# A change to a kernel

A Trainium2 kernel in Tile for eight cores. Each change is traced through the code before it is run; then its result is given, and at the end why.

## The inputs

From the reference program:

~~~python
kernel_name = 'mk_macaron_d2_jaxref_r8_441be5'
~~~

The reference program's inputs, by name, type and shape, before any split over the cores:

~~~text
L0_attn_x: bfloat16 [8, 512, 128]
L0_attn_qkv_weight: bfloat16 [384, 128]
L0_attn_qkv_weight_mask: bfloat16 [384, 128]
L0_attn_out_weight: bfloat16 [128, 128]
L0_attn_out_weight_mask: bfloat16 [128, 128]
L0_attn_out_bias: bfloat16 [128]
L0_attn_out_bias_mask: bfloat16 [128]
L0_ffn_W_base: bfloat16 [128, 128]
L0_ffn_b_base: bfloat16 [128]
L0_ffn_Wd1: bfloat16 [8, 128, 32]
L0_ffn_bd1: bfloat16 [8, 32]
L0_ffn_Wd2: bfloat16 [8, 32, 128]
L0_ffn_bd2: bfloat16 [8, 128]
L0_ffn_Wa_down: bfloat16 [8, 128, 64]
L0_ffn_ba_down: bfloat16 [8, 64]
L0_ffn_Wa_up: bfloat16 [8, 64, 128]
L0_ffn_ba_up: bfloat16 [8, 128]
L1_attn_conv_kernel: bfloat16 [3, 1, 128]
L1_attn_A_log: bfloat16 [128, 16]
L1_attn_W_bc: bfloat16 [128, 32]
L1_attn_b_bc: bfloat16 [32]
L1_attn_Dcoeff: bfloat16 [128]
L1_attn_W_dt: bfloat16 [128, 64]
L1_attn_b_dt: bfloat16 [64]
L1_attn_W_dtp: bfloat16 [64, 128]
L1_attn_b_dtp: bfloat16 [128]
L1_ffn_gate_w: bfloat16 [128, 8]
L1_ffn_bias: bfloat16 [8]
L1_ffn_up_w: bfloat16 [8, 128, 512]
L1_ffn_up_b: bfloat16 [8, 512]
L1_ffn_down_w: bfloat16 [8, 512, 128]
L1_ffn_down_b: bfloat16 [8, 128]
L1_ffn_sw_up: bfloat16 [128, 512]
L1_ffn_sb_up: bfloat16 [512]
L1_ffn_sw_down: bfloat16 [512, 128]
L1_ffn_sb_down: bfloat16 [128]
~~~

## The kernel

This version passes the check below. Parts that the changes do not touch are left out, as marked.

~~~python
from contextlib import ExitStack
import numpy as np
import ml_dtypes
import concourse.bass as bass
from concourse import mybir
F32 = mybir.dt.float32
BF = mybir.dt.bfloat16
I32 = mybir.dt.int32
U32 = mybir.dt.uint32
A = mybir.AluOpType
AF = mybir.ActivationFunctionType
X = mybir.AxisListType.X
EPS = 1e-5
SCALE = 128.0 ** -0.5
DEN_LO, DEN_HI = 1e-18, 1e22
def input_shard_spec():
    return {"L0_attn_x": (("core_a", "core_b", "hbm"), None, None)}
def _consts():
    p = np.arange(128)
    ident = np.eye(128, dtype=np.float32)
    qmask = (((p[:, None] // 8) % 4) == np.arange(4)[None, :]).astype(np.float32)
    hmask = ((p[:, None] // 8) == np.arange(16)[None, :]).astype(np.float32)
    esum = ((p[:, None] // 32) == np.arange(4)[None, :]).astype(np.float32)
    order = np.tile(-np.arange(8, dtype=np.float32)[None, :] / 16, (128, 1))
    pack = np.tile(np.array([[1, 8, 64, 512, 0, 0, 0, 0]], np.float32), (128, 1))
# ... lines 26 to 37 left out
def kernel(tc, ins, outs):
    nc = tc.nc
    V, S, G, T, SY = nc.vector, nc.scalar, nc.gpsimd, nc.tensor, nc.sync
# ... lines 41 to 50 left out
    ):
        P = {}
        def psum(stack, tag, nbig, nacc, nsmall):
            P["big"] = stack.enter_context(tc.psum_pool(name="pb" + tag, bufs=nbig))
            P["acc"] = stack.enter_context(tc.psum_pool(name="pa" + tag, bufs=nacc))
            P["small"] = stack.enter_context(tc.psum_pool(name="ps" + tag, bufs=nsmall))
        def big(dt=F32):
            return P["big"].tile([128, 1024], dt, name="big")
        def accum(shape=(128, 512), dt=F32):
            return P["acc"].tile(list(shape), dt, name="accum")
        def small(shape=(128, 512), dt=F32):
            return P["small"].tile(list(shape), dt, name="small")
        first = ExitStack()
        psum(first, "1", 3, 1, 1)
        def row(ap):
            return ap.rearrange("(o d) -> o d", o=1)
        vra = cp.tile([32, 128], BF, name="vra")
        V.memset(vra[:], 0.0)
        wz = cp.tile([128, 128], BF, name="wz")
        V.memset(wz[:], 0.0)
        epsc = cp.tile([128, 1], F32, name="epsc")
        V.memset(epsc[:], EPS)
        xb = cp.tile([128, 2, 2, 128], BF, name="xb")
        xin = ins[L0A + "x"][0].rearrange("(h p s) d -> p h s d", h=2, s=2)
        cb = cp.tile([128, 2568], BF, name="cb")
        S.preload_act_table_set("natural_log_exp_and_others")
        SY.dma_start(out=xb[:], in_=xin)
        S.dma_start(out=cb[:, 0:520], in_=cb_d[:, 0:520])
# ... lines 79 to 81 left out
        Wd2 = cp.tile([128, 2, 128], BF, name="Wd2")
        S.dma_start(out=Wd2[:], in_=ins[L0F + "Wd2"].rearrange("(g e) h d -> (e h) g d", g=2))
        vrb = cp.tile([32, 128], BF, name="vrb")
        Wd1 = cp.tile([128, 8, 32], BF, name="Wd1")
# ... lines 86 to 89 left out
        cf = cp.tile([128, 44], F32, name="cf")
        S.dma_start(out=cf[:], in_=cf_d[:, :])
        qmask, hmask, esum, order, pack = cf[:, 0:4], cf[:, 4:20], cf[:, 20:24], cf[0:1, 24:32], cf[0:1, 32:40]
        nesum = cf[:, 40:44]
        Wbase = cp.tile([128, 128], BF, name="Wbase")
        SY.dma_start(out=Wbase[:], in_=ins[L0F + "W_base"][:, :])
        Wad = cp.tile([128, 8, 64], BF, name="Wad")
        SY.dma_start(out=Wad[:], in_=ins[L0F + "Wa_down"].rearrange("e d r -> d e r"))
        Wau = cp.tile([65, 8, 128], BF, name="Wau")
        SY.dma_start(out=Wau[0:64, :, :], in_=ins[L0F + "Wa_up"].rearrange("e r o -> r e o"))
        SY.dma_start(out=Wau[64:65, :, :], in_=ins[L0F + "ba_up"].rearrange("(o e) d -> o e d", o=1))
        hb = cp.tile([128, 128], BF, name="hb")
        SY.dma_start(out=hb[:], in_=ins[L0F + "b_base"][:].partition_broadcast(128))
        wq = cp.tile([128, 4, 128], BF, name="wq")
        wqm = cp.tile([128, 4, 128], BF, name="wqm")
# ... lines 105 to 108 left out
        ob = cp.tile([128, 2, 128], BF, name="ob")
        SY.dma_start(out=ob[:, 0, :], in_=ins[L0A + "out_bias"][:].partition_broadcast(128))
        SY.dma_start(out=ob[:, 1, :], in_=ins[L0A + "out_bias_mask"][:].partition_broadcast(128))
        gw = cp.tile([128, 8], BF, name="gw")
        SY.dma_start(out=gw[:], in_=ins[L1F + "gate_w"][:, :])
        gwr = cp.tile([128, 8], BF, name="gwr")
        SY.dma_start(out=gwr[:], in_=ins[L1F + "gate_w"][0, :].partition_broadcast(128))
        gb = cp.tile([1, 8], BF, name="gb")
        SY.dma_start(out=gb[:], in_=row(ins[L1F + "bias"]))
        upw = cp.tile([128, 9, 512], BF, name="upw")
        r0 = cp.tile([128, 9, 512], BF, name="r0")
        dnw = cp.tile([128, 9, 512], BF, name="dnw")
        dnb = cp.tile([128, 128], BF, name="dnb")
# ... lines 122 to 132 left out
        alog = cp.tile([128, 16], BF, name="alog")
        SY.dma_start(out=alog[:], in_=ins[L1A + "A_log"][:, :])
        wbc = cp.tile([128, 32], BF, name="wbc")
        SY.dma_start(out=wbc[:], in_=ins[L1A + "W_bc"][:, :])
        wdt = cp.tile([128, 64], BF, name="wdt")
        SY.dma_start(out=wdt[:], in_=ins[L1A + "W_dt"][:, :])
        wdtp = cp.tile([64, 128], BF, name="wdtp")
# ... lines 140 to 150 left out
        onesf = cp.tile([128, 1], F32, name="onesf")
        V.memset(onesf[:], 1.0)
        nhalf = cp.tile([128, 4], F32, name="nhalf")
        V.memset(nhalf[:], -0.5)
        aT = cp.tile([65, 512], BF, name="aT")
        xa = [cp.tile([128, 2, 128], F32, name=f"xa{h}") for h in range(2)]
        xc = [cp.tile([128, 2, 128], F32, name=f"xc{h}") for h in range(2)]
        def vecprep(vr, name):
            pv = small((128, 32), BF)
            T.transpose(pv[:], vr[:], ident[0:32, 0:32])
            vec = cp.tile([128, 32], F32, name=name)
            V.tensor_copy(out=vec[:], in_=pv[:])
            return vec
        V.memset(aT[64:65, :], 1.0)
        W2T = cp.tile([128, 2, 128], BF, name="W2T")
        W2n = cp.tile([128, 2, 128], BF, name="W2n")
        Ghi = cp.tile([128, 2, 128], BF, name="Ghi")
        Glo = cp.tile([128, 2, 128], BF, name="Glo")
        cbl = cp.tile([128, 2], F32, name="cbl")
        b2 = cp.tile([128, 8], F32, name="b2")
        sq = cp.tile([128, 8], F32, name="sq")
        nlen = cp.tile([128, 1], F32, name="nlen")
        V.memset(nlen[:], -512.0)
        gm = cp.tile([128, 2, 128], F32, name="gm")
        bb = cp.tile([128, 8], BF, name="bb")
        cbm = cp.tile([128, 2, 4], F32, name="cbm")
        def warm(n, where=big):
            if n > 0:
                pt = where()
                for _ in range(n):
                    T.matmul(pt[:, 0:512].rearrange("p (a c) -> p a c", a=4), lhsT=wz[:], rhs=wz[:].unsqueeze(1).to_broadcast([128, 4, 128]), start=True, stop=True)
        def prep_g():
            pw = small((128, 256), BF)
            for g in range(2):
                T.transpose(pw[:, g * 128:(g + 1) * 128], Wd2[:, g, :], ident)
            pwv = pw[:].rearrange("p (g c) -> p g c", g=2)
            V.tensor_copy(out=W2T[:], in_=pwv)
            V.tensor_scalar(out=W2n[:], in0=W2T[:], scalar1=-2.0, scalar2=None, op0=A.mult)
            return None
        def prep_gg():
            pg = big()
            for g in range(2):
                T.matmul(pg[:, g * 128:(g + 1) * 128], lhsT=W2T[:, g, :], rhs=W2T[:, g, :], start=(g == 0), stop=(g == 1), skip_group_check=True)
            return pg
        def prep_h(pg):
            V.tensor_tensor(out=gm[:], in0=pg[:, 0:256].rearrange("p (g c) -> p g c", g=2), in1=blk.unsqueeze(1).to_broadcast([128, 2, 128]), op=A.mult)
            S.copy(out=Ghi[:], in_=gm[:])
        def prep_s():
            V.tensor_copy(out=bb[:], in_=P["bd2c"])
            pb = small((128, 8))
            for g in range(2):
                T.matmul(pb[:, g * 4:g * 4 + 4], lhsT=W2T[:, g, :], rhs=bb[:, 4 * g:4 * g + 4], start=(g == 0), stop=(g == 1), skip_group_check=True)
            V.tensor_scalar(out=b2[:], in0=P["bd2c"], scalar1=2.0, scalar2=None, op0=A.mult)
            V.tensor_tensor(out=sq[:], in0=P["bd2c"], in1=P["bd2c"], op=A.mult)
            V.scalar_tensor_tensor(out=cbm[:], in0=pb[:].rearrange("p (g c) -> p g c", g=2), scalar=2.0,
                                   in1=esum.unsqueeze(1).to_broadcast([128, 2, 4]), op0=A.mult, op1=A.mult)
            V.reduce_sum(out=cbl[:], in_=cbm[:], axis=X)
        WT = cp.tile([128, 4, 128], BF, name="WT")
        gwt = cp.tile([128, 4, 128], BF, name="gwt")
        def prep_bt():
            pw = big(BF)
            for c in range(4):
                T.transpose(pw[:, c * 128:(c + 1) * 128], gwt[:, c, :], ident)
            S.copy(out=WT[:].rearrange("p c o -> p (c o)"), in_=pw[:, 0:512])
        def prep_b():
            for c in range(4):
                V.scalar_tensor_tensor(out=gwt[:, c, :], in0=wqm[:, c, :], scalar=0.0, in1=wq[:, c, :], op0=A.is_gt, op1=A.mult)
            V.scalar_tensor_tensor(out=ob[:, 0, :], in0=ob[:, 1, :], scalar=0.0, in1=ob[:, 0, :], op0=A.is_gt, op1=A.mult)
        wpad = cp.tile([128, 4, 128], BF, name="wpad")
        cdiag = cp.tile([128, 4, 128], BF, name="cdiag")
        Wc = cp.tile([128, 128], BF, name="Wc")
        bc = cp.tile([128, 1], F32, name="bc")
        wrep = cp.tile([128, 2, 16, 8], BF, name="wrep")
        asel = cp.tile([128, 16, 16, 8], BF, name="asel")
        bcrep = cp.tile([128, 2], F32, name="bcrep")
        def prep_c():
            G.memset(wpad[:], 0.0)
            G.memset(wpad[:, :, 8:9], 1.0)
            V.tensor_tensor(out=gw[:], in0=gw[:], in1=gwr[:], op=A.subtract)
            V.tensor_copy(out=gw[0:1, :], in_=gb[:])
        def prep_up(es):
            for e in es:
                V.tensor_tensor(out=upw[:, e, :], in0=upw[:, e, :], in1=r0[:, e, :], op=A.subtract)
                G.tensor_copy(out=upw[0:1, e, :], in_=r0[0:1, e, :])
        def prep_vec():
            vb = P["vb"] = vecprep(vrb, "vecb")
            convk = vb[:, 0:3]
            for k in range(3):
                V.tensor_scalar(out=cdiag[:, k, :], in0=ident, scalar1=convk[:, k:k + 1], scalar2=None, op0=A.mult)
            V.tensor_scalar(out=cdiag[:, 3, :], in0=ident, scalar1=vb[:, 4:5], scalar2=None, op0=A.mult)
            bbc = cp.tile([32, 1], BF, name="bbc")
            V.tensor_copy(out=bbc[:], in_=vb[0:32, 6:7])
            bdt = P["bdt"] = cp.tile([64, 1], BF, name="bdt")
            V.tensor_copy(out=bdt[:], in_=vb[0:64, 5:6])
            P["bbc"] = bbc
        def prep_rep():
            bbc = P["bbc"]
            prp = small((128, 2))
            for a in range(2):
                T.matmul(prp[:, a:a + 1], lhsT=rep[:, a, :], rhs=bbc[:], start=True, stop=True)
            V.tensor_copy(out=bcrep[:], in_=prp[:])
        def prep_dt():
            pw2 = small((128, 128), BF)
            T.transpose(pw2[0:64, 0:128], wdt[:], ident)
            wdtT = cp.tile([64, 128], BF, name="wdtT")
            V.tensor_copy(out=wdtT[:], in_=pw2[0:64, 0:128])
            P["wdtT"] = wdtT
        def prep_wc():
            wdtT, bdt, vb = P["wdtT"], P["bdt"], P["vb"]
            pw3 = small((128, 132))
            T.matmul(pw3[:, 0:128], lhsT=wdtT[:], rhs=wdtp[:], start=True, stop=False, skip_group_check=True)
            T.matmul(pw3[:, 128:129], lhsT=wdtp[:], rhs=bdt[:], start=False, stop=True, skip_group_check=True)
            V.tensor_copy(out=Wc[:], in_=pw3[:, 0:128])
            V.tensor_tensor(out=bc[:], in0=vb[:, 3:4], in1=pw3[:, 128:129], op=A.add)
        def prep_sel():
            G.tensor_copy(out=wrep[:], in_=wbc[:].rearrange("p (a n) -> p a n", a=2).unsqueeze(3).to_broadcast([128, 2, 16, 8]))
            nega = cp.tile([128, 16], F32, name="nega")
            S.activation(out=nega[:], in_=alog[:], func=AF.Exp)
            V.tensor_scalar(out=nega[:], in0=nega[:], scalar1=-1.0, scalar2=None, op0=A.mult)
            for g in range(16):
                G.tensor_tensor(out=asel[:, g, :, :], in0=esel[:, g, :].rearrange("p (n d) -> p n d", d=8),
                                in1=nega[:].unsqueeze(2).to_broadcast([128, 16, 8]), op=A.mult)
        H = (slice(0, 256), slice(256, 512))
        ACTE, PEE, DVEE = mybir.EngineType.Activation, mybir.EngineType.PE, mybir.EngineType.DVE
        xn1 = [cp.tile([128, 2, 128], BF, name=f"xn1{h}") for h in range(2)]
        for t_ in xn1:
            G.memset(t_[:, :, 0:1], 1.0)
        def layernorm(src, one=None, act=False, between=None):
            mv, rs = ln_stats(src, act)
            if between is not None:
                between()
            return ln_apply(src, mv, rs, one)
        def ln_stats(src, act=False):
            st = wp.tile([128, 2, 6], F32, name="st")
            mv = wp.tile([128, 2, 2], F32, name="mv")
            ve = wp.tile([128, 2], F32, name="ve")
            rs = wp.tile([128, 2], F32, name="rs")
# ... lines 288 to 298 left out
        def ln_apply(src, mv, rs, one=None):
            xn = wp.tile([128, 2, 128], BF, name="xn") if one is None else xn1[one]
            lo = 0 if one is None else 1
            for t in range(2):
                V.tensor_scalar(out=xn[:, t, lo:128], in0=src[:, t, lo:128], scalar1=mv[:, t, 0:1], scalar2=rs[:, t:t + 1],
                                op0=A.subtract, op1=A.mult)
            return xn
        def xpose(xn, wide=False):
            p = big(BF) if wide else small((128, 256), BF)
            for t in range(2):
                T.transpose(p[:, t * 128:(t + 1) * 128], xn[:, t, :], ident)
            return p[:, 0:256]
        def bias_add(x, b):
            G.tensor_tensor(out=x[:], in0=x[:], in1=b.unsqueeze(1).to_broadcast([128, 2, 128]), op=A.add)
        class L0:
            def __init__(self, x, dst):
                self.x, self.dst = x, dst
                self.xT = [w1.tile([128, 256], BF, name=f"lxT{h}") for h in range(2)]
                self.hT = [[w1.tile([128, 256], BF, name=f"lhT{h}{g}") for g in range(2)] for h in range(2)]
                self.sx = [w1.tile([128, 1], F32, name=f"lsx{h}") for h in range(2)]
                self.ls = [w1.tile([128, 2], F32, name=f"lls{h}") for h in range(2)]
            def norm(self, h, lnsrc=None, act=True):
                xn = layernorm(self.x[h] if lnsrc is None else lnsrc, act=act)
                bias_add(self.x[h], hb[:])
                return xn
            def hidden(self, h, xn, wide=True):
                xT = self.xT[h]
                p = xpose(xn, wide)
                V.tensor_scalar(out=xT[:], in0=p, scalar1=1.0, scalar2=0.0, op0=A.mult, op1=A.add, accum_out=self.sx[h][:])
# ... lines 328 to 343 left out
            def loss(self, h, wide=True):
                for g in range(2):
                    self.loss_g(h, g, big() if wide and (g == 0 or h == 1) else small())
            def loss_g(self, h, g, pr):
                xT, hT = self.xT[h], self.hT[h][g]
                sl = slice(0, 256)
                T.matmul(pr[:, sl], lhsT=W2n[:, g, :], rhs=xT[:], start=True, stop=False)
                T.matmul(pr[:, sl], lhsT=Ghi[:, g, :], rhs=hT[:], start=False, stop=False)
                T.matmul(pr[:, sl], lhsT=Glo[:, g, :], rhs=hT[:], start=False, stop=True)
                junk = wp.tile([128, 256], BF, name="junk")
                V.scalar_tensor_tensor(out=junk[:], in0=pr[:, sl], scalar=cbl[:, g:g + 1], in1=hT[:], op0=A.add, op1=A.mult,
                                       accum_out=self.ls[h][:, g:g + 1])
            def front(self, h, lnsrc=None, act=True):
                xn = self.norm(h, lnsrc, act)
                self.hidden(h, xn)
                self.hidden_mm(h, act)
                self.loss(h)
            def tail(self, after=lambda h: None, wait=lambda: None, fill=lambda: None, late=lambda: None):
# ... lines 362 to 367 left out
                mx = wp.tile([1, 8], F32, name="mx")
                ix = wp.tile([1, 8], U32, name="ix")
# ... lines 370 to 398 left out
        qm = cp.tile([128, 4, 512], BF, name="qm")
        kT = cp.tile([128, 512], BF, name="kT")
        kz = cp.tile([128, 4, 512], BF, name="kz")
        G.memset(kz[:], 0.0)
        va = cp.tile([128, 4, 16, 9], BF, name="va")
        ot = cp.tile([128, 4, 128], BF, name="ot")
        okc = cp.tile([128, 2], F32, name="okc")
        def at_kz(h, g, src, copy):
            copy(out=kz[32 * g:32 * g + 32, g, H[h]], in_=src[32 * g:32 * g + 32, :])
        def at_qm(h, m, pq):
            V.tensor_scalar(out=qm[:, m, H[h]], in0=pq, scalar1=qmask[:, m:m + 1], scalar2=None, op0=A.mult)
        def at_v(h, xT, pvv):
            for t in range(2):
                sl = slice(t * 128, (t + 1) * 128)
                T.matmul(pvv[:, sl], lhsT=xT[:, sl], rhs=WT[:, 2, :], start=True, stop=True)
            V.tensor_copy(out=va[:, 2 * h:2 * h + 2, :, 0:8], in_=pvv[:].rearrange("p (t h d) -> p t h d", t=2, d=8))
        def at_xT(h, xn, wide):
            bias_add(xa[h], ob[:, 0, :])
            p = xpose(xn, wide)
            xT = wp.tile([128, 256], BF, name="axT")
            V.tensor_copy(out=xT[:], in_=p)
            return xT
        def at_exp(hooks):
            steps = [(ih, jp, m, gp) for ih in range(2) for jp in range(2) for m in range(4) for gp in range(2)]
            n = len(steps) // 2
            def qk(i):
                ih, jp, m, gp = steps[i]
                pst = big()
                for jb in range(2):
                    for u in range(2):
                        j = jp * 256 + jb * 128
                        T.matmul(pst[:, u * 512 + jb * 256:u * 512 + jb * 256 + 256], lhsT=kz[:, 2 * gp + u, j:j + 128], rhs=qm[:, m, H[ih]],
                                 start=True, stop=True)
                return pst
            psts = [qk(i) for i in range(3)]
            hooks[-1]()
            for i, (ih, jp, m, gp) in enumerate(steps):
                if i % n == 0:
                    po = accum((128, 2, 144))
                pe = wp.tile([128, 2, 2, 256], BF, name="pe", bufs=3)
# ... lines 439 to 452 left out
        def at_norm(k, po):
            pv4 = po[:].rearrange("p b (h c) -> p b h c", c=9)
            den = pv4[:, :, :, 8]
            rc = wp.tile([128, 2, 16], F32, name="rc")
            V.reciprocal(out=rc[:], in_=den)
            for b in range(2):
                V.tensor_tensor(out=ot[:, 2 * k + b, :].rearrange("p (h d) -> p h d", d=8), in0=pv4[:, b, :, 0:8],
                                in1=rc[:, b, :].unsqueeze(2).to_broadcast([128, 16, 8]), op=A.mult)
            ge = wp.tile([128, 2, 16], F32, name="ge")
            V.tensor_scalar(out=ge[:], in0=den, scalar1=DEN_LO, scalar2=None, op0=A.is_ge)
            ok = wp.tile([128, 2, 16], F32, name="ok")
            V.scalar_tensor_tensor(out=ok[:], in0=den, scalar=DEN_HI, in1=ge[:], op0=A.is_le, op1=A.mult, accum_out=okc[:, k:k + 1])
        def at_flip(k, wide=True):
            p = xpose(ot[:, 2 * k:2 * k + 2, :], wide)
            oT = wp.tile([128, 256], BF, name="oT")
            V.tensor_copy(out=oT[:], in_=p)
            return oT
        def at_proj(k, oT):
            pp = small((128, 256))
            for t in range(2):
                sl = slice(t * 128, (t + 1) * 128)
                T.matmul(pp[:, sl], lhsT=oT[:, sl], rhs=WT[:, 3, :], start=True, stop=True)
            for t in range(2):
                V.tensor_tensor(out=xc[k][:, t, :], in0=pp[:, t * 128:(t + 1) * 128], in1=xa[k][:, t, :], op=A.add)
        def at_true_max():
            qa = w1.tile([128, 512], BF, name="qa")
            V.tensor_tensor(out=qa[:], in0=qm[:, 0, :], in1=qm[:, 1, :], op=A.add)
            V.tensor_tensor(out=qa[:], in0=qa[:], in1=qm[:, 2, :], op=A.add)
            V.tensor_tensor(out=qa[:], in0=qa[:], in1=qm[:, 3, :], op=A.add)
            with tc.For_i(0, 16) as h:
                qz = w1.tile([128, 512], BF, name="qz")
                V.tensor_scalar(out=qz[:], in0=qa[:], scalar1=hmask[:, bass.ds(h, 1)], scalar2=None, op0=A.mult)
                for ib in range(4):
                    s2 = big()
                    T.matmul(s2[:, 0:512], lhsT=qz[:, ib * 128:(ib + 1) * 128], rhs=kT[:], start=True, stop=True)
                    nm = wp.tile([128, 1], F32, name="nm")
                    V.reduce_max(out=nm[:], in_=s2[:, 0:512], axis=X)
                    V.tensor_scalar(out=nm[:], in0=nm[:], scalar1=-SCALE, scalar2=None, op0=A.mult)
                    p2 = wp.tile([128, 512], BF, name="p2")
                    dn = wp.tile([128, 1], F32, name="dn")
# ... lines 493 to 496 left out
                    p2t = wp.tile([128, 512], BF, name="p2t")
# ... lines 498 to 506 left out
        class MoE:
            def __init__(self, x, dst):
                self.x, self.dst = x, dst
                self.xT = [w1.tile([128, 256], BF, name=f"mxT{h}") for h in range(2)]
                self.acc = [w1.tile([128, 2, 128], F32, name=f"macc{h}") for h in range(2)]
                self.wv = [w1.tile([128, 2, 8], F32, name=f"mwv{h}") for h in range(2)]
                self.mk = [w1.tile([128, 2, 8], F32, name=f"mmk{h}") for h in range(2)]
            def norm(self, h, act=False, between=None):
                return layernorm(self.x[h], h, act, between)
            def flip(self, h, xn):
                p = xpose(xn)
                V.tensor_copy(out=self.xT[h][:], in_=p)
            def clear(self):
                for a in self.acc:
                    G.memset(a[:], 0.0)
            def gate(self, h):
                pz = self.gate_mm(h)
                for f in self.mask(h, pz):
                    f()
                return self.score(pz)
            def gate_mm(self, h):
                pz = small((128, 2, 8))
                for t in range(2):
                    T.matmul(pz[:, t, :], lhsT=self.xT[h][:, t * 128:(t + 1) * 128], rhs=gw[:], start=True, stop=True)
                return pz
            def score(self, pz):
                sg = wp.tile([128, 2, 8], F32, name="sg")
                S.activation(out=sg[:], in_=pz[:], func=AF.Tanh, scale=0.5)
                return sg
            def mask(self, h, pz):
                m8 = wp.tile([128, 2, 8], F32, name="m8")
                return [lambda t=t: V.max(out=m8[:, t, :], in_=pz[:, t, :]) for t in range(2)] + [
                    lambda: V.tensor_tensor(out=self.mk[h][:], in0=pz[:], in1=m8[:, :, 1:2].to_broadcast([128, 2, 8]), op=A.is_ge)]
            def weigh(self, h, sg):
                for f in self.weigh_ops(h, sg):
                    f()
            def weigh_ops(self, h, sg):
                wv = self.wv[h]
                sm = wp.tile([128, 2], F32, name="sm")
                return [
                    lambda: V.scalar_tensor_tensor(out=wv[:], in0=sg[:], scalar=1.0, in1=self.mk[h][:], op0=A.add, op1=A.mult),
                    lambda: V.reduce_sum(out=sm[:], in_=wv[:], axis=X),
                    lambda: V.tensor_scalar(out=sm[:], in0=sm[:], scalar1=2e-6, scalar2=None, op0=A.add),
                    lambda: V.reciprocal(out=sm[:], in_=sm[:]),
                    lambda: (V.tensor_tensor(out=wv[:], in0=wv[:], in1=sm[:].unsqueeze(2).to_broadcast([128, 2, 8]), op=A.mult),
                             G.tensor_copy(out=wpad[:, 2 * h:2 * h + 2, 0:8], in_=wv[:])),
                ]
            def tokens(self, halves):
                pcn = small((1, 8))
                n = len(halves) * 2
                for i, (h, t) in enumerate((h, t) for h in halves for t in range(2)):
                    T.matmul(pcn[:], lhsT=onesf[:], rhs=self.mk[h][:, t, :], start=(i == 0), stop=(i == n - 1))
                return pcn
            def rank(self, pcn, prior=None):
                for f in self.rank_ops(pcn, prior):
                    f()
            def rank_ops(self, pcn, prior=None):
                key = w1.tile([1, 8], F32, name="keyd" if prior is None else "keyf")
                kx = w1.tile([1, 8], F32, name="kx")
                ix = w1.tile([1, 8], U32, name="kix")
                both = wp.tile([1, 16], F32, name="both")
                pk = w1.tile([1, 1], F32, name="pkf")
                pki = w1.tile([1, 1], I32, name="pki")
                self.key, self.kx, self.ix, self.pk = key, kx, ix, pki
                def keys():
                    if prior is None:
                        V.tensor_tensor(out=key[:], in0=pcn[:], in1=order, op=A.add)
                    else:
                        V.scalar_tensor_tensor(out=key[:], in0=prior[:], scalar=2.0 ** -10, in1=pcn[:], op0=A.mult, op1=A.add)
                return [
                    keys,
# ... lines 578 to 584 left out
            def leaders(self, engines):
                val = nc.values_load(self.pk[0:1, 0:1], engines=engines, min_val=0, max_val=9 * 4096 - 1,
                                     skip_runtime_bounds_check_because="eight experts at most, three bits per index")
                return val, [(val >> (3 * k)) & 7 for k in range(4)]
            def up(self, e, h, amid=None, parts=1):
                shared = isinstance(e, int)
                h2 = wp.tile([128, 4, 256], BF, name="h2s", bufs=2) if shared else wp.tile([128, 4, 256], BF, name="h2", bufs=4)
                pu = big()
                for c in range(4):
                    T.matmul(pu[:, c * 256:(c + 1) * 256], lhsT=upf[:, c * 128:c * 128 + 8 * 512 + 128][:, bass.ds(e * 512, 128)],
                             rhs=self.xT[h][:], start=True, stop=True)
                    if c == 1 and amid is not None:
                        amid()
                w = 256 // parts
                for k in range(parts):
                    S.activation(out=h2[:, :, k * w:k * w + w], in_=pu[:].rearrange("p (c i) -> p c i", c=4)[:, :, k * w:k * w + w], func=AF.Gelu)
                return h2
            def down_t(self, e, h2, pd, t):
                sl = slice(t * 128, (t + 1) * 128)
                for c in range(4):
                    T.matmul(pd[:, sl], lhsT=h2[:, c, sl], rhs=dnf[:, c * 128:c * 128 + 8 * 512 + 128][:, bass.ds(e * 512, 128)],
                             start=(c == 0), stop=(c == 3), skip_group_check=True)
            def final_split(self, h):
                acc, ma = self.acc[h], wp.tile([128, 2], F32, name="ma")
                return [lambda t=t: V.tensor_reduce(out=ma[:, t:t + 1], in_=acc[:, t, :], axis=X, op=A.max, apply_absolute_value=True) for t in range(2)] + self.scale_ops(h, ma)
            def down(self, e, h2, pd, first=True):
                for t in range(2):
                    sl = slice(t * 128, (t + 1) * 128)
                    for c in range(4):
                        T.matmul(pd[:, sl], lhsT=h2[:, c, sl], rhs=dnf[:, c * 128:c * 128 + 8 * 512 + 128][:, bass.ds(e * 512, 128)],
                                 start=(first and c == 0 and t == 0), stop=(c == 3), skip_group_check=True)
            def shared_up(self, h):
                return self.up(8, h)
            def shared_bias(self, h, where=small, act=False):
                pw = where((128, 256), BF)
                for t in range(2):
                    T.transpose(pw[:, t * 128:(t + 1) * 128], wpad[:, 2 * h + t, :], ident)
                wT = wp.tile([128, 256], BF, name="wT")
                (S.copy if act else V.tensor_copy)(out=wT[:], in_=pw[:])
                return wT
            def shared_end(self, h, pd, wT, init=True, act=False, held=False):
                for t in range(2):
                    sl = slice(t * 128, (t + 1) * 128)
                    T.matmul(pd[:, sl], lhsT=wT[:, sl], rhs=dnb[:], start=False, stop=True, skip_group_check=True)
                acc = self.acc[h][:].rearrange("p t d -> p (t d)")
                if held:
                    return lambda: S.copy(out=acc, in_=pd[:])
                if init:
                    (S.copy if act else V.tensor_copy)(out=acc, in_=pd[:])
                else:
                    V.tensor_tensor(out=acc, in0=pd[:], in1=acc, op=A.add)
            def index(self, k):
                return nc.values_load(self.ix[0:1, k:k + 1], engines=[PEE, DVEE], min_val=0, max_val=7,
                                      skip_runtime_bounds_check_because="max_index over eight values is in 0..7")
            def slot(self, e, h, init=False):
                h2 = self.up(e, h)
                pd = accum((128, 256))
                self.down(e, h2, pd)
                return lambda: self.combine(e, h, pd, init)
            def combine(self, e, h, pd, init):
                for f in self.combine_ops(e, h, pd, init):
                    f()
            def combine_ops(self, e, h, pd, init=False):
                return [lambda t=t: self.combine_t(e, h, pd, init, t) for t in range(2)]
            def combine_t(self, e, h, pd, init, t):
                wvf = self.wv[h][:].rearrange("p t e -> p (t e)")
                acc = self.acc[h]
                sl = slice(t * 128, (t + 1) * 128)
                w = wvf[:, 8 * t:8 * t + 8][:, bass.ds(e, 1)]
                if init:
                    V.tensor_scalar(out=acc[:, t, :], in0=pd[:, sl], scalar1=w, scalar2=None, op0=A.mult)
                else:
                    V.scalar_tensor_tensor(out=acc[:, t, :], in0=pd[:, sl], scalar=w, in1=acc[:, t, :], op0=A.mult, op1=A.add)
            def rest(self, halves, more4, more6, after=lambda: None):
                with tc.If(more4, preferred_fallthrough_block=False):
                    for k in (4, 5):
                        e = self.index(k)
                        for h in halves:
                            self.slot(e, h)()
                    with tc.If(more6(), preferred_fallthrough_block=False):
                        for k in (6, 7):
                            e = self.index(k)
                            for h in halves:
                                self.slot(e, h)()
                    after()
            def final(self, h):
                for f in self.final_ops(h):
                    f()
            def final_ops(self, h):
                ma = wp.tile([128, 2], F32, name="ma")
                return [lambda: V.tensor_reduce(out=ma[:], in_=self.acc[h][:], axis=X, op=A.max, apply_absolute_value=True)] + self.scale_ops(h, ma)
            def scale_ops(self, h, ma):
                acc = self.acc[h]
                return [
                    lambda: V.tensor_scalar(out=ma[:], in0=ma[:], scalar1=2.0, scalar2=2e-5, op0=A.mult, op1=A.add),
                    lambda: V.reciprocal(out=ma[:], in_=ma[:]),
                ] + [lambda t=t: V.scalar_tensor_tensor(out=self.dst[h][:, t, :], in0=acc[:, t, :], scalar=ma[:, t:t + 1], in1=self.x[h][:, t, :],
                                                        op0=A.mult, op1=A.add) for t in range(2)]
        xp = cp.tile([128, 514], BF, name="xp")
        u2 = cp.tile([128, 512], BF, name="u2")
        dt = cp.tile([128, 512], BF, name="dtb")
        v = cp.tile([128, 512], BF, name="v")
        Br = cp.tile([128, 512], BF, name="Br")
        Cr = cp.tile([128, 512], BF, name="Cr")
        LEN, BEG = (255, 256), (0, 256)
        al = cp.tile([128, 16, 258], F32, name="al")
        be = cp.tile([128, 16, 258], BF, name="be")
        vg = cp.tile([128, 16, 256], BF, name="vg")
        hs0 = cp.tile([128, 16, 258], BF, name="hs0")
# ... lines 694 to 697 left out
        chs = cp.tile([128, 16, 512], BF, name="chs")
        def mb_in(h, p, act=False):
            (S.copy if act else V.tensor_copy)(out=xp[:, 1 + 256 * h:257 + 256 * h].rearrange("d (p s) -> d s p", s=2), in_=p.rearrange("d (s p) -> d s p", s=2))
        def mb_conv(a, b):
            n = b - a
            pc = small()
            for k in range(3):
                T.matmul(pc[:, 0:n], lhsT=cdiag[:, k, :], rhs=xp[:, a + k:b + k], start=(k == 0), stop=(k == 2))
            th = wp.tile([128, 257], F32, name="th")
            S.activation(out=th[:, 0:n], in_=pc[:, 0:n], func=AF.Exp, scale=-1.0)
            S.activation(out=th[:, 0:n], in_=th[:, 0:n], func=AF.Ln, bias=1.0)
            S.activation(out=th[:, 0:n], in_=th[:, 0:n], func=AF.Exp, scale=-1.0)
            return pc, th
        def mb_dt(a, b, pc, th):
            n = b - a
            V.tensor_tensor(out=u2[:, a:b], in0=th[:, 0:n], in1=pc[:, 0:n], op=A.mult)
            pd = small()
            T.matmul(pd[:, 0:n], lhsT=Wc[:], rhs=u2[:, a:b], start=True, stop=True)
            et = wp.tile([128, 257], F32, name="et")
            S.activation(out=et[:, 0:n], in_=pd[:, 0:n], func=AF.Exp, bias=bc[:])
            S.activation(out=dt[:, a:b], in_=et[:, 0:n], func=AF.Ln, bias=1.0)
        def mb_bc(a, b):
            n = b - a
            pbc, pcc = accum(), small()
            for k, p in enumerate((pbc, pcc)):
                T.matmul(p[:, 0:n], lhsT=lhs(wrep, k), rhs=u2[:, a:b], start=True, stop=True)
            return pbc, pcc
        def mb_c(a, b, pcc):
            S.activation(out=Cr[:, a:b], in_=pcc[:, 0:b - a], func=AF.Identity, bias=bcrep[:, 1:2])
        def mb_v(a, b, pbc):
            V.tensor_tensor(out=v[:, a:b], in0=dt[:, a:b], in1=xp[:, 1 + a:1 + b], op=A.mult)
            V.tensor_scalar(out=Br[:, a:b], in0=pbc[:, 0:b - a], scalar1=bcrep[:, 0:1], scalar2=None, op0=A.add)
        def lhs(w, g):
            return w[:, g, :, :].rearrange("p n d -> p (n d)")
        def mb_alpha(q, c, apart=False):
            n, a = LEN[c], BEG[c]
            b = a + n
            if apart:
                pa, pv = accum()[:], small()[:]
            else:
                pg = big()
                pa, pv = pg[:, 0:512], pg[:, 512:1024]
            for k in range(2):
                T.matmul(pa[:, k * 256:k * 256 + n], lhsT=lhs(asel, 2 * q + k), rhs=dt[:, a:b], start=True, stop=True)
            for k in range(2):
                T.matmul(pv[:, k * 256:k * 256 + n], lhsT=esel[:, 2 * q + k, :], rhs=v[:, a:b], start=True, stop=True)
            S.activation(out=al[:, 2 * q:2 * q + 2, 2:2 + n], in_=pa.rearrange("p (k l) -> p k l", k=2)[:, :, 0:n], func=AF.Exp)
            S.copy(out=vg[:, 2 * q:2 * q + 2, 0:n], in_=pv.rearrange("p (k l) -> p k l", k=2)[:, :, 0:n])
        def mb_be(q, c, eng=None):
            n, a = LEN[c], BEG[c]
            (eng or V).tensor_tensor(out=be[:, 2 * q:2 * q + 2, 2:2 + n], in0=vg[:, 2 * q:2 * q + 2, 0:n],
                            in1=Br[:, a:a + n].unsqueeze(1).to_broadcast([128, 2, n]), op=A.mult)
        def mb_scan(q, c, eng=None):
            n, a = LEN[c], BEG[c]
            if c == 0:
                hs = hs0[:, 2 * q:2 * q + 2, :]
            else:
                hst = wp.tile([128, 2, 258], BF, name="hs", bufs=3)
                hs = hst[:]
            flat = lambda ap: ap.rearrange("p k l -> p (k l)")
            V.tensor_tensor_scan(out=flat(hs), data0=flat(al[:, 2 * q:2 * q + 2, :]), data1=flat(be[:, 2 * q:2 * q + 2, :]),
                                 initial=0.0, op0=A.mult, op1=A.add)
            (eng or G).tensor_tensor(out=chs[:, 2 * q:2 * q + 2, a:a + n], in0=hs[:, :, 2:2 + n],
                                     in1=Cr[:, a:a + n].unsqueeze(1).to_broadcast([128, 2, n]), op=A.mult)
        def mb_mid_alpha():
            pg = small((128, 32))
            for g in range(16):
                T.matmul(pg[:, g:g + 1], lhsT=lhs(asel, g), rhs=dt[:, 255:256], start=True, stop=True)
            for g in range(16):
                T.matmul(pg[:, 16 + g:17 + g], lhsT=esel[:, g, :], rhs=v[:, 255:256], start=True, stop=True)
            alm = wp.tile([128, 16], F32, name="alm")
            S.activation(out=alm[:], in_=pg[:, 0:16], func=AF.Exp)
            return alm, pg
        def mb_mid(alm, pg):
            bem = wp.tile([128, 16], F32, name="bem")
            h255 = be[:, :, 1]
            return [
                lambda: V.tensor_tensor(out=bem[:], in0=pg[:, 16:32], in1=Br[:, 255:256].to_broadcast([128, 16]), op=A.mult),
                lambda: V.tensor_tensor(out=alm[:], in0=alm[:], in1=hs0[:, :, 256], op=A.mult),
                lambda: V.tensor_tensor(out=h255, in0=alm[:], in1=bem[:], op=A.add),
                lambda: V.tensor_tensor(out=chs[:, :, 255], in0=h255, in1=Cr[:, 255:256].to_broadcast([128, 16]), op=A.mult),
            ]
        def mb_y(h, py, lo=0, hi=16):
            if lo == 0:
                for t in range(2):
                    T.matmul(py[:, t * 128:(t + 1) * 128], lhsT=xp[:, 1 + 256 * h:257 + 256 * h].rearrange("d (p s) -> d s p", s=2)[:, t, :],
                             rhs=cdiag[:, 3, :], start=(t == 0), stop=False, skip_group_check=True)
            for g in range(lo, hi):
                for t in range(2):
                    T.matmul(py[:, t * 128 + g * 8:t * 128 + g * 8 + 8], lhsT=chs[:, g, H[h]].rearrange("c (p s) -> c s p", s=2)[:, t, :], rhs=sel8,
                             start=False, stop=(g == 15 and t == 1), skip_group_check=True)
            return py
        def mb_add(h, py):
            for t in range(2):
                V.tensor_tensor(out=xc[h][:, t, :], in0=py[:, t * 128:(t + 1) * 128], in1=xa[h][:, t, :], op=A.add)
        ev = [cp.tile([128, 8, 256], BF, name=f"ev{h}") for h in range(2)]
        def share(cc, h):
            return cc.remote_dma_broadcast_einops(ev[h][:], xo[h][:].rearrange("p t d -> p (t d)"), remote_sem=cc.sems[0], repeat="R p f -> S p R f")
        def store(h):
            SY.dma_start(out=out[:, H[h], :].rearrange("r (p s) d -> p r (s d)", s=2), in_=ev[h][:])
        EXPLN, GELU = "natural_log_exp_and_others", "gelu_and_others"
        M = lambda *e: tc.manual_schedule(engines=set(e))
# ... lines 800 to 802 left out
        G.tensor_scalar(out=hb[:], in0=hb[:], scalar1=0.5, scalar2=None, op0=A.mult)
        for h in range(2):
            G.tensor_tensor(out=xa[h][:], in0=xb[:, h, :, :], in1=hb[:].unsqueeze(1).to_broadcast([128, 2, 128]), op=A.add)
        fa, fc = L0(xa, xa), L0(xc, xa)
        fr = []
        with M(ACTE, PEE, DVEE):
# ... lines 809 to 818 left out
            fa.hidden_mm(0, 2)
            xns.append(ln_apply(xb[:, 1, :, :], *lns[1]))
            fa.hidden(1, xns[1])
            V.tensor_tensor(out=Glo[:], in0=gm[:], in1=Ghi[:], op=A.subtract)
# ... lines 823 to 826 left out
            fa.loss(1)
            fa.tail(lambda h: fr.append(ln_stats(xa[h], act=True)), lambda: (prep_b(), warm(2)), lambda: warm(1), prep_bt)
            warm(8)
            xT = at_xT(0, ln_apply(xa[0], *fr[0]), True)
# ... lines 831 to 834 left out
            pk, pq = pk[:, 0:256], pq[:, 0:256]
            at_kz(0, 0, pk, S.copy)
            at_qm(0, 0, pq)
            at_kz(0, 1, pk, S.copy)
            S.copy(out=kT[:, H[0]], in_=pk)
            for g in (2, 3):
                at_kz(0, g, kT[:, H[0]], G.tensor_copy)
            at_qm(0, 1, pq)
            at_v(0, xT, small((128, 256)))
            xn = ln_apply(xa[1], *fr[1])
            at_qm(0, 2, pq)
            at_qm(0, 3, pq)
        def front1a():
            fr.append(at_xT(1, xn, False))
        def front1b():
            pkq = small()
            for c in (1, 0):
                T.matmul(pkq[:, 256 - 256 * c:512 - 256 * c], lhsT=WT[:, c, :], rhs=fr[2][:], start=True, stop=True)
            V.tensor_copy(out=kT[:, H[1]], in_=pkq[:, 0:256])
            for g in range(4):
                at_kz(1, g, kT[:, H[1]], G.tensor_copy)
            for m in range(4):
                at_qm(1, m, pkq[:, 256:512])
        st8 = {}
        with M(ACTE, PEE):
            at_exp({
# ... lines 861 to 870 left out
                17: lambda: st8.update(oT=at_flip(0, False)),
                18: lambda: (at_proj(0, st8["oT"]), st8.update(xn=fc.norm(0, act=False))),
                23: lambda: fc.hidden(0, st8["xn"], wide=False),
                24: lambda: fc.hidden_mm(0, act=False, wide=False),
                26: lambda: fc.loss_g(0, 0, small()),
                28: lambda: fc.loss_g(0, 1, small()),
            })
        with M(ACTE, PEE, DVEE):
# ... lines 879 to 885 left out
            oki = wp.tile([1, 1], I32, name="oki")
            okj = wp.tile([1, 2], F32, name="okj")
            V.tensor_scalar(out=okj[:], in0=pok[:], scalar1=1.0, scalar2=0.0, op0=A.mult, op1=A.add, accum_out=oki[:])
            warm(8)
            xn = ln_apply(xc[1], *ln1)
            bias_add(xc[1], hb[:])
            fc.hidden(1, xn)
            warm(2)
            fc.hidden_mm(1)
# ... lines 895 to 905 left out
        xo = [w1.tile([128, 2, 128], BF, name=f"xo{h}") for h in range(2)]
        md, mf = MoE(xa, xa), MoE(xc, xo)
        md.clear()
        with M(ACTE, PEE, DVEE):
            lns = []
            fc.tail(lambda h: lns.append(ln_stats(xa[h], act=True)), lambda: warm(2, small), lambda: warm(2, small), lambda: warm(7, small))
            xns = [ln_apply(xa[h], *lns[h], one=h) for h in range(2)]
            S.preload_act_table_set(GELU)
# ... lines 914 to 918 left out
            def second():
                pz.append(md.gate_mm(1))
                for f in md.mask(1, pz[1]):
                    f()
                sgs.append(md.score(pz[0]))
            h2s = [md.up(8, 0, second)]
            sgs.append(md.score(pz[1]))
            md.rank(md.tokens([0, 1]))
            h2s.append(md.up(8, 1))
            pds = small((128, 256))
            md.down(8, h2s[0], pds)
            for h in range(2):
                md.weigh(h, sgs[h])
            val, es = md.leaders(mybir.ALL_ENGINES)
        md.rest((0, 1), val >= 5 * 4096, lambda: val >= 7 * 4096)
        with M(ACTE, PEE, DVEE):
            p = []
            def dn(k, h):
                p.append(accum((128, 256)))
                md.down(es[k], U[4 * h + k], p[-1])
            def cm(k, h):
                md.combine(es[k], h, p[4 * h + k], False)
            U = [md.up(e, 0) for e in es[:2]]
            wT = [md.shared_bias(h, accum) for h in range(2)]
            U.append(md.up(es[2], 0))
            md.shared_end(0, pds, wT[0], init=False)
            U.append(md.up(es[3], 0))
            dn(0, 0)
            cm(0, 0)
            U.append(md.up(es[0], 1))
            dn(1, 0)
            cm(1, 0)
# ... lines 951 to 953 left out
            cm(3, 0)
            U.append(md.up(es[1], 1))
            md.final(0)
            ln0 = ln_stats(xa[0])
            U.append(md.up(es[2], 1))
            pds = small((128, 256))
            md.down(8, h2s[1], pds)
            U.append(md.up(es[3], 1))
            dn(0, 1)
            md.shared_end(1, pds, wT[1], init=False)
            cm(0, 1)
            warm(5, accum)
            xn = ln_apply(xa[0], *ln0)
            px = xpose(xn)
            dn(1, 1)
            mb_in(0, px)
# ... lines 970 to 976 left out
            cm(3, 1)
            md.final(1)
            pbc = mb_bc(0, 255)
            mb_v(0, 255, pbc[0])
# ... lines 981 to 985 left out
            mb_alpha(1, 0)
            xn = ln_apply(xa[1], *ln1)
            mb_be(1, 0)
            mb_alpha(2, 0)
            mb_in(1, xpose(xn), True)
        def weave(*lists):
            for k in range(max(len(l) for l in lists)):
                for l in lists:
                    if k < len(l):
                        l[k]()
        with M(ACTE, DVEE, PEE):
            for q in (3, 4):
                mb_alpha(q, 0)
            cv = mb_conv(255, 512)
            mb_be(2, 0)
            mb_scan(1, 0)
            mb_be(3, 0)
# ... lines 1003 to 1035 left out
            mb_add(0, py)
            xn = mf.norm(0, act=True, between=lambda: mb_scan(3, 1))
            warm(4, small)
            mb_alpha(6, 1)
            mb_alpha(7, 1)
            S.preload_act_table_set(GELU)
            mb_be(4, 1)
            mf.flip(0, xn)
            mb_scan(4, 1)
            pz = mf.gate_mm(0)
# ... lines 1046 to 1055 left out
            weave(mf.rank_ops(pcn, md.key), mf.weigh_ops(0, sg))
            mb_be(7, 1)
            wT = mf.shared_bias(0, where=accum, act=True)
            mb_y(1, py, 8, 12)
            mb_scan(6, 1)
            val, es = mf.leaders(mybir.ALL_ENGINES)
        mf.rest((0,), val >= 5 * 4096, lambda: val >= 7 * 4096)
        with M(ACTE, DVEE, PEE):
            seed = mf.shared_end(0, pd, wT, held=True)
            mb_scan(7, 1, V)
            h2s = [mf.up(es[0], 0)]
            h2s.append(mf.up(es[1], 0))
            mb_y(1, py, 12, 14)
            pds, cb = [], []
            def dn(i, where=accum):
                pds.append(where((128, 256)))
                mf.down(es[i], h2s[i], pds[i])
                cb.extend(mf.combine_ops(es[i], 0, pds[i]))
            mb_y(1, py, 14)
            mb_add(1, py)
            seed()
            h2s.append(mf.up(es[2], 0))
            dn(0, small)
            h2s.append(mf.up(es[3], 0))
            dn(1)
            dn(2)
            xn = mf.norm(1, between=lambda: (cb[0](), cb[1]()))
            cb[2]()
            mf.flip(1, xn)
            cb[3]()
            pz = mf.gate_mm(1)
            for f in mf.mask(1, pz):
                f()
            sg = mf.score(pz)
            hu = [mf.up(es[0], 1)]
            dn(3)
            hu.append(mf.up(es[1], 1))
            tot = mf.tokens([1])
            hu.append(mf.up(8, 1))
            pd = [small((128, 256))]
            mf.down(es[0], hu[0], pd[0])
            weave(mf.weigh_ops(1, sg), cb[4:8])
            u4 = w1.tile([1, 1], I32, name="u4")
            u6 = w1.tile([1, 1], I32, name="u6")
            def beyond(u, r):
                uj = wp.tile([1, 8], F32, name="uj")
                V.scalar_tensor_tensor(out=uj[:], in0=mf.key[:], scalar=mf.kx[:, r:r + 1], in1=tot[:], op0=A.is_lt, op1=A.mult, accum_out=u[:])
            hu.append(mf.up(es[2], 1))
            weave(mf.final_ops(0), [lambda: beyond(u4, 3), lambda: beyond(u6, 5)])
            pd.append(accum((128, 256)))
            mf.down(es[1], hu[1], pd[1])
            mf.combine(es[0], 1, pd[0], True)
            wT = mf.shared_bias(1)
            pd.append(accum((128, 256)))
            mf.down(8, hu[2], pd[2])
            hu.append(mf.up(es[3], 1, parts=2))
            mf.combine(es[1], 1, pd[1], False)
            mf.shared_end(1, pd[2], wT, init=False)
            BC = "counts of at most 1024 picks"
            load = lambda u: nc.values_load(u[0:1, 0:1], min_val=0, max_val=1 << 12, skip_runtime_bounds_check_because=BC)
            pd.append(small((128, 256)))
            mf.down(es[2], hu[3], pd[3])
            mf.combine(es[2], 1, pd[3], False)
            more4 = load(u4)
            pt = [accum((128, 256)), big()]
            for t in range(2):
                mf.down_t(es[3], hu[4], pt[t], t)
            mf.combine_t(es[3], 1, pt[0], False, 0)
            mf.combine_t(es[3], 1, pt[1], False, 1)
            for f in mf.final_split(1):
                f()
        with tc.collective(replica_groups=[list(range(8))], shared_outs=[ev[0][:]], sems=1) as cc:
            inc = share(cc, 0)
            cc.wait_inc(cc.sems[0], inc, acquire=[ev[0][:]])
        store(0)
        mf.rest((1,), more4 > 0, lambda: load(u6) > 0, lambda: mf.final(1))
        with tc.collective(replica_groups=[list(range(8))], shared_outs=[ev[1][:]], sems=1) as cc:
            inc = share(cc, 1)
            cc.wait_inc(cc.sems[0], inc, acquire=[ev[1][:]])
        store(1)
~~~

## The check

Each version is built for the chip and then run in the instruction-level simulator with its race detector on. The run must end, and the outputs must be finite and agree with the reference within bounds. A version can fail by a data race, a semaphore race, a deadlock, NaN or inf, wrong values, a read of memory that it has not written, or a refusal by the build. The simulator fills memory that was never written with NaN and refuses most reads of bytes that still belong to an earlier tile. Tile gives a tile its slot at its first write; tiles of one tag take their slots in the order in which the code first writes them, while other ready work may be reordered; a deadlock over slots is found when the kernel is built. The race detector takes semaphore waits and drains, with what follows from them, as order. Queue order serves between TensorE's matmuls and transposes, except in the row-tile case below; on another engine it does not order a compute instruction's write after an earlier compute instruction's read, whatever the distance. It also counts as data races, when nothing orders them, two engines on one PSUM bank and 32-partition quadrant, reads included; two matmuls from different row tiles of one tiling mode into one bank and quadrant; and two Pool instructions in which different Q7 cores both read or both write the same 16 partitions, the cores being counted from each operand's start partition. A wait on an engine's compute instruction covers its earlier compute instructions. Most reads of SBUF or PSUM bytes last written under another tensor's name are refused, padding included.

## Change 1, to the kernel above

~~~diff
--- before.py
+++ after.py
@@ -628,7 +628,7 @@
                     T.matmul(pd[:, sl], lhsT=wT[:, sl], rhs=dnb[:], start=False, stop=True, skip_group_check=True)
                 acc = self.acc[h][:].rearrange("p t d -> p (t d)")
                 if held:
-                    return lambda: S.copy(out=acc, in_=pd[:])
+                    return lambda: V.tensor_tensor(out=acc, in0=pd[:], in1=acc, op=A.add)
                 if init:
                     (S.copy if act else V.tensor_copy)(out=acc, in_=pd[:])
                 else:
@@ -930,7 +930,7 @@
             for h in range(2):
                 md.weigh(h, sgs[h])
             val, es = md.leaders(mybir.ALL_ENGINES)
-        md.rest((0, 1), val >= 5 * 4096, lambda: val >= 7 * 4096)
+        md.rest((0, 1), val >= 0, lambda: val >= 0)
         with M(ACTE, PEE, DVEE):
             p = []
             def dn(k, h):
@@ -993,6 +993,7 @@
                 for l in lists:
                     if k < len(l):
                         l[k]()
+        G.memset(mf.acc[0][:], 0.0)
         with M(ACTE, DVEE, PEE):
             for q in (3, 4):
                 mb_alpha(q, 0)
@@ -1059,7 +1060,7 @@
             mb_y(1, py, 8, 12)
             mb_scan(6, 1)
             val, es = mf.leaders(mybir.ALL_ENGINES)
-        mf.rest((0,), val >= 5 * 4096, lambda: val >= 7 * 4096)
+        mf.rest((0,), val >= 0, lambda: val >= 0)
         with M(ACTE, DVEE, PEE):
             seed = mf.shared_end(0, pd, wT, held=True)
             mb_scan(7, 1, V)
@@ -1073,13 +1074,12 @@
                 cb.extend(mf.combine_ops(es[i], 0, pds[i]))
             mb_y(1, py, 14)
             mb_add(1, py)
-            seed()
             h2s.append(mf.up(es[2], 0))
             dn(0, small)
             h2s.append(mf.up(es[3], 0))
             dn(1)
             dn(2)
-            xn = mf.norm(1, between=lambda: (cb[0](), cb[1]()))
+            xn = mf.norm(1, between=lambda: (seed(), cb[0](), cb[1]()))
             cb[2]()
             mf.flip(1, xn)
             cb[3]()
@@ -1106,20 +1106,20 @@
             mf.down(es[1], hu[1], pd[1])
             mf.combine(es[0], 1, pd[0], True)
             wT = mf.shared_bias(1)
+            hu.append(mf.up(es[3], 1, parts=2))
             pd.append(accum((128, 256)))
             mf.down(8, hu[2], pd[2])
-            hu.append(mf.up(es[3], 1, parts=2))
             mf.combine(es[1], 1, pd[1], False)
             mf.shared_end(1, pd[2], wT, init=False)
             BC = "counts of at most 1024 picks"
             load = lambda u: nc.values_load(u[0:1, 0:1], min_val=0, max_val=1 << 12, skip_runtime_bounds_check_because=BC)
             pd.append(small((128, 256)))
             mf.down(es[2], hu[3], pd[3])
-            mf.combine(es[2], 1, pd[3], False)
-            more4 = load(u4)
             pt = [accum((128, 256)), big()]
             for t in range(2):
                 mf.down_t(es[3], hu[4], pt[t], t)
+            more4 = load(u4)
+            mf.combine(es[2], 1, pd[3], False)
             mf.combine_t(es[3], 1, pt[0], False, 0)
             mf.combine_t(es[3], 1, pt[1], False, 1)
             for f in mf.final_split(1):
@@ -1128,7 +1128,7 @@
             inc = share(cc, 0)
             cc.wait_inc(cc.sems[0], inc, acquire=[ev[0][:]])
         store(0)
-        mf.rest((1,), more4 > 0, lambda: load(u6) > 0, lambda: mf.final(1))
+        mf.rest((1,), more4 >= 0, lambda: load(u6) >= 0, lambda: mf.final(1))
         with tc.collective(replica_groups=[list(range(8))], shared_outs=[ev[1][:]], sems=1) as cc:
             inc = share(cc, 1)
             cc.wait_inc(cc.sems[0], inc, acquire=[ev[1][:]])
~~~

### Trace

1. Hunks in order.
 - `shared_end`, held branch: ScalarE copy becomes a VectorE add of `pd` (PSUM) and `acc` (SBUF fp32 [128, 256]).
 - First `md.rest`: both conditions become `val >= 0`.
 - `G.memset(mf.acc[0][:], 0.0)`: new GpSimd write, tag `macc0` in `w1`.
 - `mf.rest((0,), ...)`: conditions become `val >= 0`.
 - `seed()` moves from before `up(es[2], 0)` into `norm(1)`'s `between`, ahead of `cb[0]`.
 - `up(es[3], 1, parts=2)` moves ahead of `pd[2]`'s matmuls.
 - `load(u4)` and the `es[2]` combine move behind both `down_t` calls, load first.
 - `mf.rest((1,), ...)`: conditions become `>= 0`.

2. Does always taking the branches change the sums? The first four experts come from `(val >> (3 * k)) & 7`; `index(k)` gives ranks 4 to 7. Keys are distinct by construction: `order` steps by 1/16 in the first MoE, and the second adds `prior * 2^-10`. With counts of at most 256 and steps of 2^-14, 22 bits suffice in fp32. Thus ranks 4 to 7 are the other four experts. A token that did not pick one has `mk` 0, hence weight 0. A zero weight times a finite `pd` adds 0; a nonzero one adds a due contribution. The lines making `ix` are left out.

3. Who writes the accumulators before the branch reads them? `combine_t` with `init=False` reads `acc`. For `md`, `md.clear()` zeroes both halves, and the later `shared_end(..., init=False)` and combines add. For `mf` half 0, the new memset covers all [128, 2, 128]; rest adds four terms, seed adds the shared term, and `cb` adds four more. Closed by `G.memset(mf.acc[0][:], 0.0)`. For half 1, `mf.combine(es[0], 1, pd[0], True)` initialises it well before rest.

4. Could the held seed still overwrite rest's terms? It now reads `in1=acc` and writes the sum. Its operands are one PSUM and one SBUF input of the same partitions; the Trainium skill's PSUM page allows at most one PSUM tensor input on VectorE. Legal.

5. Can the memset collide with `md.acc[0]`, which has the same name? If `w1` has one slot, the memset waits for that tile's release. Its last printed accessor is `md.final(0)`, in an earlier section, so no cycle exists. GpSimd writes SBUF only here.

6. Does the late seed strand `pd`'s PSUM slot? PE order is `up(es[2])`, `dn(0, small)`, `up(es[3])`, `dn(1)`, `dn(2)`, while VectorE goes `mb_add`, statistics, seed, `cb[0]`. The allocation of `pd` is left out. Suppose `dn(0)` needs its slot: seed waits for shared_end's matmuls and `py`, both earlier on PE, and not for any `dn`. Suppose `dn(1)` or `dn(2)` needs it: seed still runs ahead of `cb[0]`. No circular wait follows from the printed lines.

7. Is `h2` short when `up(es[3], 1)` moves? Tag `h2` has 4 slots; `hu[0]`, `hu[1]`, `hu[3]`, `hu[4]` fill them, and the shared `hu[2]` uses `h2s`. The fourth displaces `h2s[3]`, last read by `dn(3)` earlier on PE. `big` is released by the Gelus, which wait only for PE.

8. Tail PSUM: `pt[0]` is the third `accum` after `pd[1]` and `pd[2]`. Their readers, `combine(es[1])` and `shared_end`, stand before `down_t` on VectorE, so delaying the `pd[3]` combine blocks neither. `pd[3]` is a `small` tile, and no later `small` tile is needed before its combine. `pt[1]` is `big`.

9. Does the moved load read a finished `u4`? `beyond(u4, 3)` was written in the earlier weave and Tile orders the load after it. The load itself depends on no combine.

10. Final branch: after the slots, `mf.final(1)` recomputes `xo[1]` from complete `acc[1]` and unchanged `xc[1]`; the second `share` follows. The first result from `final_split` is merely overwritten. Gelu remains the table in use for these `up` calls.

11. Are the conditions legal? They are the same comparison forms with constant 0; any folding by the builder cannot be seen. The bodies, nested ones included, were already built, so their slots and sizes are unchanged.

12. The riskiest access is the rest body's read of `mf.acc[0]`, closed by the new memset; the late seed is closed by the add. No fault was found, so the forecast is a pass, with remaining doubt over the now executed bodies and the left-out pool sizes.

Verdict before the run: it passes the check (chance of passing: 80 in 100).

### Result

The version passed the check.

## Why change 1 passed

A near version read memory that it had not written, or went out of bounds:

~~~text
concourse.bass_interp.WorkerFailure: Worker process crashed during simulation: 1 (exit code 1), 2 (exit code 1), 3 (exit code 1), 4 (exit code 1), 5 (exit code 1), 6 (exit code 1), 7 (exit code 1), 8 (exit code 1)
Worker 1 raised RuntimeError: Attempt to read data for sbuf tensor macc0_1433 (id: 237) accessed memory that's potentially conflicting with
- macc0_1425 (line 511, id: 229)
(The other workers' errors are in this exception's `raised`, and on stderr.)
~~~

From that version to this one:

~~~diff
--- before.py
+++ after.py
@@ -629,5 +629,5 @@
                 acc = self.acc[h][:].rearrange("p t d -> p (t d)")
                 if held:
-                    return lambda: S.copy(out=acc, in_=pd[:])
+                    return lambda: V.tensor_tensor(out=acc, in0=pd[:], in1=acc, op=A.add)
                 if init:
                     (S.copy if act else V.tensor_copy)(out=acc, in_=pd[:])
@@ -994,4 +994,5 @@
                     if k < len(l):
                         l[k]()
+        G.memset(mf.acc[0][:], 0.0)
         with M(ACTE, DVEE, PEE):
             for q in (3, 4):
@@ -1074,5 +1075,4 @@
             mb_y(1, py, 14)
             mb_add(1, py)
-            seed()
             h2s.append(mf.up(es[2], 0))
             dn(0, small)
@@ -1080,5 +1080,5 @@
             dn(1)
             dn(2)
-            xn = mf.norm(1, between=lambda: (cb[0](), cb[1]()))
+            xn = mf.norm(1, between=lambda: (seed(), cb[0](), cb[1]()))
             cb[2]()
             mf.flip(1, xn)
~~~

The place that could most easily have broken is the first read of `mf.acc[0]`. With `mf.rest((0,), val >= 0, ...)` the body now runs, and `self.slot(e, h)()` reaches `combine_t` with `init=False`, which uses `in1=acc[:, t, :]`. Before the change the first write of that tile was the held `S.copy(out=acc, in_=pd[:])`, called after the branch.

The near version lacks the memset. Its message says that a read of `macc0_1433` conflicts with `macc0_1425`: two tiles of one name, with ids eight apart. Each `MoE` makes eight tiles and `md, mf = MoE(xa, xa), MoE(xc, xo)` makes both objects, so they are `mf.acc[0]` and the earlier `md.acc[0]`; the first printed read of `mf.acc[0]` is the first combine in rest. The rule comes from the message and the check: most reads of bytes still belonging to an earlier tile are refused.

`G.memset(mf.acc[0][:], 0.0)` writes all [128, 2, 128] elements under the new name before the section and the branch. `md.acc[0]` was last read in the printed code by `md.final(0)`, earlier.

The memset alone would not keep the values: a held copy after rest would erase rest's terms. `in1=acc, op=A.add` keeps them, and `seed()` before `cb[0]` still precedes the remaining combines. In the kernel before the change, `val >= 5 * 4096` guarded the early read; if that branch were taken, the same read would come first (not run).

On a chip. No chip run of this version is shown, and a pass in the simulator leaves that open.

The trace in hindsight. The forecast was right. Step 3 decided it by asking who writes `mf.acc[0]` before rest reads it and naming the memset; step 4 added the copy that would have erased the terms. Step 5 saw the shared name `macc0`, which the near version's message confirms as shared memory.

No step's conclusion is proved false, but the bit count in step 2 is one short: a key of the second MoE can reach 256 + 512 * 2^-10 in steps of 2^-14, which takes 23 bits, still within the 24 of fp32. Step 2 left the lines making `ix` and part of `rank_ops` unseen, step 6 the allocation of `pd`, and step 11 the builder's folding of conditions. The pass settles that the build and simulated run accept these; it does not show whether the constant conditions were folded.

To carry over. When a branch that was conditional is made to run always, look for the first write of each accumulator it adds into, and check that a later initialising copy does not erase what the branch added.
